# A change to a kernel

A Trainium2 kernel in raw Bass. Each change is traced through the code before it is run; then its result is given, and at the end why.

## The inputs

The reference program's inputs, by name, type and shape:

~~~text
L0_attn_x: float32 [2, 1024, 128]
L0_attn_Wq: float32 [128, 128]
L0_attn_bq: float32 [128]
L0_attn_Wk: float32 [128, 128]
L0_attn_bk: float32 [128]
L0_attn_Wv: float32 [128, 128]
L0_attn_bv: float32 [128]
L0_attn_Wp: float32 [128, 128]
L0_attn_bp: float32 [128]
L0_attn_rel_bias_table: float32 [32, 16]
L0_ffn_Wr: float32 [128, 8]
L0_ffn_norm_w: float32 [8, 128]
L0_ffn_Wg: float32 [8, 128, 256]
L0_ffn_Wu: float32 [8, 128, 256]
L0_ffn_Wd: float32 [8, 256, 128]
L0_ffn_f_norm: float32 [128]
L0_ffn_fWg: float32 [128, 64]
L0_ffn_fWu: float32 [128, 64]
L0_ffn_fWd: float32 [64, 128]
~~~

## The kernel

This version passes the check below. Parts that the changes do not touch are left out, as marked.

~~~python
from contextlib import ExitStack
import concourse.bass as bass
from concourse import mybir
F32 = mybir.dt.float32
BF16 = mybir.dt.bfloat16
U32 = mybir.dt.uint32
I32 = mybir.dt.int32
ALU = mybir.AluOpType
ACT = mybir.ActivationFunctionType
AX = mybir.AxisListType
P = 128
B, T, C = 2, 1024, 128
H, D = 16, 8
TPB = T // P
TT = B * TPB
HG = 4
NG = B * H // HG
CH = 4
NCH = TT // CH
CW = CH * P
NB = 32
NV = 3 * P
QK_ROWS = 9 * D
M_ROW = QK_ROWS
VW = 32
E_NUM, FF, F4, CAP = 8, 256, 64, 512
STACK_IN = 6 * 16
WARM_FIRST, WARM_STACK, WARM_SLOTS = 8, 8, 32
NBUF = 3
PBUF = 4
ROW = C + 4
SCALE = float(D) ** -0.5
LN_EPS, RMS_EPS = 1e-5, 1e-6
FAR = 1.0e6
BIG = 3.0e38
UNITS = [(0, 0), (0, 1), (0, 2), (0, 3), (1, 0), (1, 4), (1, 1), (1, 5), (1, 2), (1, 6), (1, 3), (1, 7)]
NU = len(UNITS)
SUNITS = [(0, (0, 1, 2, 3))] + [(t, hs) for t in (1, 2, 3) for hs in ((0, 1), (2, 3))] \
    + [(t, (g,)) for t in (4, 5, 6, 7) for g in range(HG)]
AV_LAG = 3
AV_AT = [0, 3, 1, 0, 4, 4, 3, 2, 3, 4, 3, 2]
Y_AT = (10, 4)
S_AT = [0, 0, 2, 3, 5, 7, 12, 13, 18, 21, 24, 25, 28, 30, 32, 34, 38, 40, 41, 44, 46, 48, 50]
M_AT = 58
def first_col(qb, kt):
    return max(0, kt - CH * qb) * P
def near(qb, kt):
    lo, hi = max(kt, CH * qb), min(kt + 2, CH * qb + CH)
    return (lo - CH * qb) * P, (hi - CH * qb) * P, (lo - kt) * P
NEAR = [n for n, u in enumerate(UNITS) if near(*u)[0] < near(*u)[1]]
NN = len(NEAR)
def s_offset(t, k):
    return k * (t + 1) * P if t < 2 else k * 512
SPANS = [(0, TPB), (TPB, TT)]
SPAN_ENDS = {end // CH - 1: i for i, (_, end) in enumerate(SPANS)}
SPAN_STARTS = {first: i for i, (first, _) in enumerate(SPANS)}
TOKENS_AT = {0: [("A", 0), ("A", 1)], 1: [("B", 0), ("B", 1)], 5: [("C", 0), ("C", 1)], 6: [("D", 0)],
             9: [("A", 2), ("X", 0), ("E", 0)], 10: [("NEAR", 10)], 11: [("NEAR", 11), ("B", 2)]}
LAST_NEAR = [10, 11]
N_FLIP = H * 2 * P // 512
TOKENS_LAST = [("A", 3), ("B", 3), ("F", 0), ("F", 1), ("C", 2), ("C", 3), ("D", 1), ("X", 1), ("E", 1),
               ("F", 2), ("F", 3), ("G", 0), ("G", 1), ("G", 2), ("G", 3)]
def exp_plan(last):
    out = []
    for u in range(NU):
        back = -1 if u < AV_LAG else 0
        tile = (u - AV_LAG) % NU
        items = [("ST", u, g) for g in range(HG)]
        av = [("AV", tile, back)]
        if tile == NU - 1 or tile == CH - 1:
            av.append(("EVAC", 1 if tile == NU - 1 else 0, back))
        items[AV_AT[u]:AV_AT[u]] = av
        if u == Y_AT[1]:
            items.append(("Y", 1, -1))
        if u == Y_AT[0] - 2 * last:
            items.append(("Y", 0, 0))
        out += items
    return out
def plan(prev, do_s, do_t, last):
    out = []
    for n, item in enumerate(exp_plan(last) + [None]):
        if do_s:
            out += [("S", su) for su in range(len(SUNITS)) if S_AT[su] == n]
            if n == M_AT:
                out.append(("M",))
        if n % 6 == 5 and n // 6 < N_FLIP and not do_t:
            out.append(("FLIP", n // 6))
        if item and do_t and (prev or item[0] == "ST" or item[-1] == 0):
            out.append(item)
        if last and item and item[0] == "ST" and item[2] == HG - 1:
            out += TOKENS_AT.get(item[1], [])
    if last:
        out += [("AV", t, 0) for t in range(NU - AV_LAG, NU)] + [("EVAC", 1, 0), ("Y", 1, 0)]
    return out
def positive(v):
    return not isinstance(v, int) or v > 0
def layer_kernel(nc, x, Wq, bq, Wk, bk, Wv, bv, Wp, bp, table, Wr, norm_w, Wg, Wu, Wd, f_norm,
                 fWg, fWu, fWd, c_wide, c_onehot, c_mask, c_rows, c_ones, out):
    ctx = ExitStack()
    with ctx:
        def sb(name, shape, dt=F32):
            return ctx.enter_context(nc.sbuf_tensor(name, shape, dt))
        def sem(name):
            return ctx.enter_context(nc.semaphore(name))
        q_parts = nc.dram_tensor("q_parts", [NG, 3, D, HG * T], BF16, kind="Internal")
        k_parts = nc.dram_tensor("k_parts", [NG, 3, D, HG * T], BF16, kind="Internal")
        g_vec = nc.dram_tensor("g_vec", [H, NV], F32, kind="Internal")
        r_vec = nc.dram_tensor("r_vec", [H, NV], BF16, kind="Internal")
        slots = nc.dram_tensor("slots", [E_NUM * CAP, ROW], F32, kind="Internal")
        ps_slot = ctx.enter_context(nc.psum_tensor("ps_slot", [P, 2, 1024], F32))
        ps_st = ctx.enter_context(nc.psum_tensor("ps_st", [P, 3, 512], F32))
        ps_av = ctx.enter_context(nc.psum_tensor("ps_av", [P, 512], F32))
        wide = sb("wide", [P, 2 * T + 5 * P + E_NUM + TT])
        cos_t, sin_t = wide[:, 0:T], wide[:, T:2 * T]
        ident = wide[:, 2 * T:2 * T + P]
        below = wide[:, 2 * T + P:2 * T + 2 * P]
        swap = wide[:, 2 * T + 2 * P:2 * T + 4 * P]
        flip = wide[:, 2 * T + 4 * P:2 * T + 5 * P]
        expert_no = wide[:, 2 * T + 5 * P:2 * T + 5 * P + E_NUM]
        token_no = wide[:, 2 * T + 5 * P + E_NUM:2 * T + 5 * P + E_NUM + TT]
        onehot = sb("onehot", [NB, 2 * NV])
        vmask = sb("vmask", [H, 2, NV])
        tab = sb("tab", [NB, H])
        ident_b = sb("ident_b", [P, P], BF16)
        flip_b = sb("flip_b", [P, P], BF16)
        below_b = sb("below_b", [P, P], BF16)
        ones_b = sb("ones_b", [P, P], BF16)
        x_sb = sb("x_sb", [P, TT, C])
        w_attn = sb("w_attn", [P, 8, C])
        bcol = sb("bcol", [P, 2])
        bcol_perm = sb("bcol_perm", [P, 4])
        bv_row = sb("bv_row", [P, C])
        bp_row = sb("bp_row", [P, C])
        stats = sb("stats", [P, TT, 6])
        mv = sb("mv", [P, TT, 2])
        rstd = sb("rstd", [P, 2, TT])
        newton = sb("newton", [P, 4, TT])
        q_stack = sb("q_stack", [P, NBUF, HG, T], BF16)
        k_stack = sb("k_stack", [P, NBUF, HG, T], BF16)
        v_all = sb("v_all", [P, NG, TPB * HG * D])
        v_grp = sb("v_grp", [P, NBUF, TPB, HG, VW])
        f_all = sb("f_all", [P, H * 2 * P])
        b_all = sb("b_all", [P, H * 2 * P], BF16)
        f_grp = sb("f_grp", [P, NBUF, HG, 2 * P])
        b_grp = sb("b_grp", [P, NBUF, HG, 2 * P], BF16)
        probs = sb("probs", [P, PBUF, HG, 512])
        neg_max = sb("neg_max", [P, HG, TPB])
        max_rest = sb("max_rest", [P, HG * TPB])
        max_parts = sb("max_parts", [P, 3, HG * TPB], BF16)
        max_rows = sb("max_rows", [3 * HG * TPB, P], BF16)
        y_raw = sb("y_raw", [P, 2, 512])
        y_rcp = sb("y_rcp", [P, 2, CH, HG])
# ... lines 153 to 171 left out
        def stack_floats(st, buf, n):
            return st[:, buf, :, :].rearrange("p g t -> p (g t)").bitcast(F32).rearrange("p (e f) -> p e f", e=n)
        wg_all, wu_all = stack_floats(q_stack, 2, E_NUM), stack_floats(k_stack, 2, E_NUM)
        wd_all = stack_floats(k_stack, 0, 2 * E_NUM)
        def col(i, n=1):
            return small[:, i * TT:(i + n) * TT].rearrange("p (t k) -> p t k", k=n)
# ... lines 178 to 290 left out
        def step_args(i):
            return [(2 + 3 * i + j, (2 + j) % NBUF, i + (2 + j) // NBUF) for j in range(3)]
        def slot_base(s):
            if isinstance(s, int) and s < 2:
                return 24 * s
            return 26 * s - 3
        def base_parity(s):
            return slot_base(s) % 2 if isinstance(s, int) else 1
        def flip_bank(j):
            return ps_st[:, j % 4, :] if j % 4 < 3 else ps_av[:, :]
        def load_tiles(eng, dst, vec):
            src = bass.AP(tensor=vec, offset=0, ap=[[1, P], [NV, H], [1, 2 * P]])
            eng.dma_start(dst[:, :].rearrange("p (h c) -> p h c", h=H), src).then_inc(toep_in, 16)
        def load_group(eng, dst, src, n, buf, sems):
            w = HG * 2 * P
            eng.dma_start(dst[:, buf, :, :].rearrange("p g c -> p (g c)"),
                          src[:, bass.ds((n % (H // HG)) * w, w)]).then_inc(sems[buf], 16)
        @block.sync
        def _(sp):
            for c in range(NCH):
                sp.dma_start(x_sb[:, c * CH:(c + 1) * CH, :], x_tiles[:, c * CH:(c + 1) * CH, :]).then_inc(x_in[c], 16)
                if c == 1:
                    for i, w in enumerate((Wq, Wk, Wv, Wp)):
                        sp.dma_start(w_attn[:, i, :], w[:, :]).then_inc(w_in, 16)
            def store_parts(c):
                for i, dst in enumerate((q_parts, k_parts)):
                    sp.wait_ge(part_lo, 2 * c + i + 1)
                    for a in range(3):
                        n0, tok = (c // 2) * 4, (c % 2) * CW
                        ap = bass.AP(tensor=dst, offset=(n0 * 3 + a) * HG * D * T + tok,
                                     ap=[[3 * HG * D * T, 4], [T, HG * D], [1, CW]])
                        sp.dma_start(ap, part_f[i][c % 2][:, a, :]).then_inc(parts_out[i][c % 2], 16)
# ... lines 323 to 340 left out
            def load_stack(n, buf):
                for a in range(3):
                    sp.dma_start(q_stack[24 * a:24 * a + 24, buf, :, :].rearrange("p g t -> p (g t)"),
                                 bass.AP(tensor=q_parts, offset=n * (3 * HG * D * T) + a * (HG * D * T),
                                         ap=[[0, 3], [HG * T, D], [1, HG * T]])).then_inc(stack_in[buf], 16)
                sp.dma_start(k_stack[0:QK_ROWS, buf, :, :].rearrange("p g t -> p (g t)"),
                             bass.AP(tensor=k_parts, offset=n * (3 * HG * D * T),
                                     ap=[[0, 3], [HG * T, 3 * D], [1, HG * T]])).then_inc(stack_in[buf], 16)
                sp.dma_start(q_stack[M_ROW:M_ROW + 3, buf, :, :].rearrange("p g t -> p (g t)").bitcast(F32),
                             c_ones[3:6, 0:HG * T // 2]).then_inc(stack_in[buf], 16)
                load_group(sp, b_grp, b_all, n, buf, stack_in)
# ... lines 352 to 365 left out
            def step(s, buf, fill, more=True):
                if more:
                    if positive(48 * (s - 1)):
                        sp.wait_ge(near_done, NN * (s - 1))
                        sp.sem_inc(stack_free, 1)
                    load_stack((s + 1) % NG, (buf + 1) % NBUF)
                    load_group(sp, f_grp, f_all, s + 1, (buf + 1) % NBUF, factors_in)
                sp.wait_ge(mrows_sb, s + 1)
                sp.dma_start(q_stack[M_ROW:M_ROW + 3, buf, :, :].rearrange("a g (t p) -> a (g t) p", p=P),
                             max_rows[:, :]).then_inc(mrows_in, 16)
# ... lines 376 to 384 left out
            def load_slots(e, i):
                src = slots[bass.ds(e * CAP, CAP), :].rearrange("(p j) c -> p j c", j=4)
                sp.dma_start(slot_in[i], src).then_inc(es_in[i], 16)
# ... lines 388 to 392 left out
            def more_slots(e, i):
                sp.wait_ge(ewt_done, 2 * (e - 1))
                sp.sem_inc(slots_free, 1)
                load_slots(e, i)
# ... lines 397 to 400 left out
        def _(pool):
# ... lines 402 to 431 left out
            def step(s, buf, fill, last=False):
                fbuf = (buf - 1) % NBUF
                pool.wait_ge(factors_in[fbuf], 16 * (fill + 1))
                for r, u in enumerate(NEAR):
                    if last and u in LAST_NEAR:
                        continue
                    qb, kt = UNITS[u]
                    lo, hi, fo = near(qb, kt)
                    pr = probs[:, u % PBUF, :, lo:hi]
                    pool.wait_ge(exp_done, 48 * (s - 1) + HG * (u + 1))
                    if fo == 0:
                        diag = probs[:, u % PBUF, :, lo:lo + P]
                        pool.sem_inc(tile_seen, 1)
                        pool.affine_select(out=diag, in_=diag, compare_op=ALU.is_ge, fill=0.0, base=0,
                                           pattern=[[0, HG], [1, P]], channel_multiplier=-1).then_inc(masked, 1)
                        pool.wait_ge(masked, TPB * (s - 1) + kt + 1)
                    pool.tensor_tensor(pr, pr, f_grp[:, fbuf, :, fo:fo + hi - lo], ALU.mult).then_inc(near_done, 1)
            step(1, 1, 0)
            with pool.Fori(0, 2) as i:
                for j, (s, buf, _) in enumerate(step_args(i)):
                    step(s, buf, i + (1 + j) // NBUF)
            step(NG, NG % NBUF, (NG - 1) // NBUF, last=True)
# ... lines 454 to 463 left out
            def add_rows(e, i):
                pool.wait_ge(eo_done, 5 * (e + 1))
                if positive(e):
                    pool.wait_ge(added, 64 * e)
                    pool.sem_inc(add_turn, 1)
                for j in range(4):
                    pool.indirect_dma_start(out[:, :], bass.IndirectOffsetOnAxis(ap=e_tok[:, i, j:j + 1], axis=0),
                                            e_out[i][:, j, :], None, bounds_check=B * T + CAP - 1,
                                            oob_is_err=True, compute_op=ALU.add).then_inc(added, 16)
# ... lines 473 to 479 left out
        def _(act):
# ... lines 481 to 488 left out
            def copy_xnT(c):
                act.wait_ge(xnT_ps, c + 1)
                if c >= 2:
                    act.wait_ge(v_ps, c - 1)
                act.activation(xnT[c % 2], ps_av[:, :], ACT.Copy).then_inc(xnT_sb, 1)
# ... lines 494 to 507 left out
            def copy_v(n, buf):
                act.activation(v_grp[:, buf, :, :, 0:D],
                               v_all[:, bass.ds(n, 1), :].rearrange("p a (t g d) -> p (a t) g d", g=HG, d=D),
                               ACT.Copy).then_inc(v_copied, 1)
            def token_exp(b):
                act.wait_ge(ex_ready, b + 1)
                part = col(16, 9)[:, SPANS[b][0]:SPANS[b][1], :]
                act.activation(part, part, ACT.Exp).then_inc(ex_done, 1)
            def step(s, buf, fill, prev=True, do_s=True, last=False):
                for what in plan(prev, do_s, True, last):
                    if what[0] == "X":
                        token_exp(what[1])
                    if what[0] == "M":
                        copy_v(s, buf)
                    if what[0] == "ST":
                        u, g = what[1:]
                        qb, kt = UNITS[u]
                        c0 = first_col(qb, kt)
                        if g == 0 and (u >= PBUF or positive(NU * (s - 1))):
                            act.wait_ge(av_done, NU * (s - 1) + u - PBUF + 1)
                        n = HG * u + g
                        act.wait_ge(scores, 48 * (s - 1) + n + 1)
                        act.activation(probs[:, u % PBUF, g, c0:512], ps_st[:, n % 3, c0:512], ACT.Exp,
                                       scale=SCALE).then_inc(exp_done, 1)
                    if what[0] == "EVAC":
                        qb, back = what[1:]
                        act.wait_ge(av_done, NU * (s + back) - (NU - 4 if qb == 0 else 0))
                        old = 2 * (s + back - 1) + (1 if qb else -1)
                        if positive(old):
                            act.wait_ge(y_rcp_done, old)
                        act.activation(y_raw[:, qb, :], ps_av[:, :], ACT.Copy).then_inc(y_evac, 1)
# ... lines 539 to 556 left out
            step(NG, NG % NBUF, 0, do_s=False, last=True)
            for kind, c in TOKENS_LAST:
                if kind == "X":
                    token_exp(c)
                elif kind == "F":
                    act.wait_ge(fgu_ps, c + 1)
                    if c >= 2:
                        act.wait_ge(f_act_done, c - 1)
                    act.activation(tmp_g[0:F4, c % 2, :], ps_st[0:F4, 2 * (c % 2), :], ACT.Gelu).then_inc(f_gelu, 1)
            def turned(e, i):
                act.wait_ge(eT_ps, e + 1)
                if positive(e - 1):
                    act.wait_ge(gu_ps, 2 * (e - 1))
                act.activation(slotT[i], ps_slot[:, 0, i * 512:(i + 1) * 512], ACT.Copy).then_inc(eT_sb, 1)
            def gelu(e, c):
                act.wait_ge(gu_ps, 2 * e + c + 1)
                if positive(2 * e + c - 1):
                    act.wait_ge(e_gated, 2 * e + c - 1)
                act.activation(tmp_g[:, c, :], ps_st[:, c, :], ACT.Gelu).then_inc(e_gelu, 1)
# ... lines 576 to 594 left out
        def _(pe):
            def keep_warm(n):
                some = wide[:, 2 * T:2 * T + 2 * P].bitcast(BF16)
                with pe.Fori(0, n):
                    pe.matmul(ps_av[:, :], ones_b[:, :], some, start=True, stop=True)
# ... lines 600 to 612 left out
            def turn_xn(c):
                pe.wait_ge(xn_done, CH * (c + 1))
                if c >= 1:
                    pe.wait_ge(xnT_sb, c)
                for t in range(CH):
                    mm = pe.transpose(ps_av[:, t * P:(t + 1) * P], xn[c % 2][:, t, :], ident)
                mm.then_inc(xnT_ps, 1)
# ... lines 620 to 636 left out
            def s_unit(s, buf, k, slot, su):
                t, heads = SUNITS[su]
                w = (t + 1) * P
                if positive(k - 1):
                    pe.wait_ge(slot_used, k - 1)
                for j, g in enumerate(heads):
                    o = s_offset(t, j)
                    b0 = max(0, (t - 1) * P)
# ... lines 645 to 655 left out
            def token_unit(what, k, slot):
                kind, c = what
                unit_at[what] = k
                pe.wait_ge(slot_used, k - 1)
                if kind == "A":
                    if c >= 2:
                        pe.wait_ge(slot_used, unit_at["Y", c % 2] + 1)
                    for t in range(CH):
                        mm = pe.transpose(ps_slot[:, slot, t * P:(t + 1) * P],
                                          y_all[:, c * CH + t, :, :].rearrange("p a c -> p (a c)"), ident)
                elif kind == "B":
                    pe.wait_ge(slot_used, unit_at["A", c] + 1)
                    for t in range(CH):
                        mm = pe.matmul(ps_slot[:, slot, t * P:(t + 1) * P], yT[c % 2][:, t * P:(t + 1) * P],
                                       w_attn[:, 3, :], start=True, stop=True)
                elif kind == "C":
                    pe.wait_ge(u_done, CH * (c + 1))
                    for t in range(CH):
                        mm = pe.transpose(ps_slot[:, slot, t * P:(t + 1) * P], u_rows[:, c * CH + t, 0:C], ident)
                elif kind == "D":
                    first, end = SPANS[c]
                    for t in range(end - first):
                        tile = first + t
                        if tile % CH == 0:
                            pe.wait_ge(slot_used, unit_at["C", tile // CH] + 1)
                        mm = pe.matmul(ps_slot[:, slot, t * E_NUM:(t + 1) * E_NUM], uT[:, tile * P:(tile + 1) * P],
                                       router[:, :], start=True, stop=True)
                else:
                    pe.wait_ge(sel_done, c + 1)
                    first, end = SPANS[c]
                    w = (end - first) * E_NUM
                    pe.matmul(ps_slot[:, slot, 0:w], below_b[:, :], sel_b[:, first * E_NUM:end * E_NUM],
                              start=True, stop=False)
                    for t in range(1, end):
                        lo = max(first, t)
                        mm = pe.matmul(ps_slot[:, slot, (lo - first) * E_NUM:w], ones_b[:, :],
                                       sel_b[:, (lo - t) * E_NUM:(end - t) * E_NUM], start=False, stop=(t == end - 1))
                mm.then_inc(slot_full, 1)
            def step(s, buf, fill, prev=True, do_s=True, do_t=True, last=False):
# ... lines 695 to 699 left out
                for what in plan(prev, do_s, do_t, last):
                    if what[0] == "ST":
# ... lines 702 to 709 left out
                        pe.matmul(ps_st[:, n % 3, c0:512], k_stack[:, tbuf, g, kt * P:(kt + 1) * P],
                                  q_stack[:, tbuf, g, qb * 512 + c0:qb * 512 + 512],
                                  start=True, stop=True).then_inc(scores, 1)
                    elif what[0] == "AV":
                        u, back = what[1:]
                        qb, kt = UNITS[u]
# ... lines 716 to 718 left out
                        if last and back == 0 and u in LAST_NEAR:
                            pe.wait_ge(last_near_done, LAST_NEAR.index(u) + 1)
                        elif u in NEAR:
                            pe.wait_ge(near_done, NN * n + NEAR.index(u) + 1)
                        else:
                            pe.wait_ge(exp_done, 48 * n + HG * (u + 1))
                        if u in (0, 4) and positive(2 * n + (u == 4)):
                            pe.wait_ge(y_evac, 2 * n + (1 if u == 4 else 0))
                        if u == 0:
                            pe.wait_ge(v_copied, n + 1)
                        for g in range(HG):
                            mm = pe.matmul(ps_av[32 * g:32 * g + VW, c0:512], v_grp[:, vb, kt, g, :],
                                           probs[:, u % PBUF, g, c0:512], start=(u in (0, 4)), stop=(u in (3, 11)),
                                           skip_group_check=True)
                        mm.then_inc(av_done, 1)
                    elif what[0] == "FLIP":
                        j = what[1]
                        if j >= 4:
                            pe.wait_ge(flip_sb, j - 3)
                        pe.matmul(flip_bank(j), flip, f_all[:, j * 512:(j + 1) * 512], start=True, stop=True).then_inc(flip_ps, 1)
                    elif what[0] == "S":
                        s_unit(s, buf, k + n_slot, (slot + n_slot) % 2, what[1])
                        n_slot += 1
                    elif what[0] == "Y":
                        qb, back = what[1:]
                        if last and back == 0:
                            unit_at["Y", qb] = k + n_slot
                        pe.wait_ge(y_evac, 2 * (s - 1 + back) + qb + 1)
                        pe.wait_ge(slot_used, k + n_slot - 1)
                        for t in range(CH):
                            mm = pe.transpose(ps_slot[:, (slot + n_slot) % 2, t * P:(t + 1) * P],
                                              y_raw[:, qb, t * P:(t + 1) * P], ident)
                        mm.then_inc(slot_full, 1)
                        n_slot += 1
                    elif what[0] in "ABCDE":
                        token_unit(what, k + n_slot, (slot + n_slot) % 2)
                        n_slot += 1
                    elif what[0] == "M":
                        pe.wait_ge(msplit, 4 * (s + 1))
                        pe.wait_ge(slot_used, k + n_slot - 1)
                        pe.transpose(ps_slot[0:3 * HG * TPB, (slot + n_slot) % 2, 0:P // 2].bitcast(BF16),
                                     max_parts[:, :, :].rearrange("p a n -> p (a n)"), ident_b[:, :]).then_inc(slot_full, 1)
                        n_slot += 1
                return k + n_slot
            pe.wait_ge(rope_half, 4 * NCH)
            pe.wait_ge(v_done, NCH)
            pe.wait_ge(vec_done, 2)
            pe.wait_ge(toep_in, 32)
            pe.wait_ge(ones_in, 16)
            pe.wait_ge(xnT_sb, NCH)
            keep_warm(WARM_STACK)
            step(0, 0, 0, prev=False, do_t=False)
            pe.wait_ge(flip_sb, N_FLIP)
            step(1, 1, 0, prev=False)
            with pe.Fori(0, 2) as i:
                for a in step_args(i):
                    step(*a)
            k = step(NG, NG % NBUF, 0, do_s=False, last=True)
            for what in TOKENS_LAST:
                kind, c = what
                if kind == "F":
                    if c == 0:
                        pe.wait_ge(fw_done, 1)
                        pe.wait_ge(exp_done, 48 * NG)
                        pe.wait_ge(y_evac, 2 * NG)
                        pe.wait_ge(slot_used, unit_at["C", 1] + 1)
                    if c >= 2:
                        pe.wait_ge(f_act_done, c - 1)
                    up = ps_st[0:F4, 1, :] if c % 2 == 0 else ps_av[0:F4, :]
                    pe.matmul(ps_st[0:F4, 2 * (c % 2), :], fw[:, 0:F4], uT[:, c * CW:(c + 1) * CW], start=True, stop=True)
                    pe.matmul(up, fw[:, F4:2 * F4], uT[:, c * CW:(c + 1) * CW], start=True, stop=True).then_inc(fgu_ps, 1)
                elif kind == "G":
                    pe.wait_ge(slot_used, k)
                    pe.wait_ge(f_act_done, c + 1)
                    for t in range(CH):
                        tile = c * CH + t
                        mm = pe.matmul(ps_slot[:, tile // 8, (tile % 8) * C:(tile % 8 + 1) * C],
                                       f_act[c][0:F4, t * P:(t + 1) * P], fw[0:F4, 2 * F4:2 * F4 + C],
                                       start=True, stop=True)
                    mm.then_inc(f_ps, 1)
                elif kind != "X":
                    token_unit(what, k, k % 2)
                    k += 1
            def turn(e, i, n):
                pe.wait_ge(es_in[i], 16 * (n + 1))
                if positive(e - 1):
                    pe.wait_ge(eT_sb, e - 1)
                for j in range(4):
                    mm = pe.transpose(ps_slot[:, 0, i * 512 + j * P:i * 512 + (j + 1) * P], slot_in[i][:, j, 0:C], ident)
                mm.then_inc(eT_ps, 1)
            def gate_up(e, i, c):
                pe.wait_ge(eT_sb, e + 1)
                pe.wait_ge(ew_done, 2 * (e + 1))
                if positive(2 * e + c - 1):
                    pe.wait_ge(e_gated, 2 * e + c - 1)
                pe.matmul(ps_st[:, c, :], wgu[i][:, c * P:(c + 1) * P], slotT[i], start=True, stop=True)
                up = ps_st[:, 2, :] if c == 0 else ps_av[:, :]
                pe.matmul(up, wgu[i][:, FF + c * P:FF + (c + 1) * P], slotT[i], start=True,
                          stop=True).then_inc(gu_ps, 1)
            def down(e, i):
                pe.wait_ge(e_gated, 2 * (e + 1))
                for j in range(4):
                    for c in range(2):
                        mm = pe.matmul(ps_slot[:, 1, i * 512 + j * C:i * 512 + (j + 1) * C],
                                       gated[i][:, c, j * P:(j + 1) * P],
                                       wd_all[:, bass.ds(2 * e + c, 1), :].rearrange("p a c -> p (a c)"),
                                       start=(c == 0), stop=(c == 1))
                mm.then_inc(eo_ps, 1)
            keep_warm(WARM_SLOTS)
            pe.wait_ge(base_done, TT // 2)
            turn(0, 0, 0)
            gate_up(0, 0, 0)
            turn(1, 1, 0)
            gate_up(0, 0, 1)
            pe.wait_ge(base_done, TT)
            with pe.Fori(0, E_NUM // 2 - 1) as k:
                gate_up(2 * k + 1, 1, 0)
                down(2 * k, 0)
                turn(2 * k + 2, 0, k + 1)
                gate_up(2 * k + 1, 1, 1)
                gate_up(2 * k + 2, 0, 0)
                down(2 * k + 1, 1)
                turn(2 * k + 3, 1, k + 1)
                gate_up(2 * k + 2, 0, 1)
            gate_up(E_NUM - 1, 1, 0)
            down(E_NUM - 2, 0)
            gate_up(E_NUM - 1, 1, 1)
            down(E_NUM - 1, 1)
        @block.vector
        def _(dve):
            dve.wait_ge(c_in, 48)
            dve.tensor_copy(ident_b[:, :], ident).then_inc(const_b, 1)
            dve.tensor_copy(flip_b[:, :], flip).then_inc(const_b, 1)
            dve.tensor_copy(below_b[:, :], below).then_inc(const_b, 1)
            own = [0]
            def after(ins):
                own[0] += 1
                ins.then_inc(in_order, 1)
                dve.wait_ge(in_order, own[0])
            def rsqrt(dst, v, t):
                after(dve.tensor_scalar(dst.bitcast(U32), v.bitcast(U32), 1, None, ALU.logical_shift_right))
                after(dve.tensor_scalar(dst.bitcast(I32), dst.bitcast(I32), -1.0, float(0x5F3759DF), ALU.mult, ALU.add))
                for _ in range(3):
                    after(dve.tensor_tensor(t, dst, dst, ALU.mult))
                    after(dve.scalar_tensor_tensor(out=t, in0=t, scalar=-0.5, in1=v, op0=ALU.mult, op1=ALU.mult))
                    after(dve.scalar_tensor_tensor(out=dst, in0=t, scalar=1.5, in1=dst, op0=ALU.add, op1=ALU.mult))
            stat_count = [0]
            def norm_stats(src, tiles):
                for t in tiles:
                    dve.bn_stats(stats[:, t, :], src[:, t, :]).then_inc(st_done, 1)
                stat_count[0] += len(tiles)
                dve.wait_ge(st_done, stat_count[0])
                for t in tiles:
                    dve.bn_aggr(mv[:, t, :], stats[:, t, :]).then_inc(mv_done, 1)
                dve.wait_ge(mv_done, stat_count[0])
            def first_norm(tiles):
                norm_stats(x_sb, tiles)
                r, n = slice(tiles[0], tiles[-1] + 1), len(tiles)
                after(dve.tensor_scalar(newton[:, 0, 0:n], mv[:, r, 1], LN_EPS, None, ALU.add))
                rsqrt(rstd[:, 0, r], newton[:, 0, 0:n], newton[:, 1, 0:n])
            def normalise(c):
                if c >= 2:
                    dve.wait_ge(xnT_ps, c - 1)
                for t in range(CH):
                    tile = c * CH + t
                    dve.tensor_scalar(xn[c % 2][:, t, :], x_sb[:, tile, :], mv[:, tile, 0:1], rstd[:, 0, tile:tile + 1],
                                      ALU.subtract, ALU.mult).then_inc(xn_done, 1)
            dve.wait_ge(x_in[0], 16)
            dve.wait_ge(x_in[1], 16)
            first_norm(range(TPB))
            normalise(0)
            normalise(1)
# ... lines 891 to 897 left out
            dve.wait_ge(x_in[3], 16)
            first_norm(range(TPB, TT))
            dve.wait_ge(bswap_sb, 1)
            dve.wait_ge(rope_in, 32)
# ... lines 902 to 924 left out
            def step(s, buf, fill, prev=True, do_s=True, do_t=True, last=False):
                k, slot = slot_base(s), base_parity(s)
                n_slot, n_max = 0, 0
                for what in plan(prev, do_s, do_t, last):
                    if what[0] == "NEAR":
                        u = what[1]
                        lo, hi, fo = near(*UNITS[u])
                        dve.wait_ge(exp_done, 48 * (s - 1) + HG * (u + 1))
                        pr = probs[:, u % PBUF, :, lo:hi]
                        dve.scalar_tensor_tensor(out=pr, in0=pr, scalar=BIG,
                                                 in1=f_grp[:, (buf - 1) % NBUF, :, fo:fo + hi - lo],
                                                 op0=ALU.min, op1=ALU.mult).then_inc(last_near_done, 1)
                    if what[0] not in "SYMABCDE":
                        continue
                    here = (slot + n_slot) % 2
                    if what[0] in "ABCDE":
                        token_unit(what, k + n_slot, here)
                    elif what[0] == "S":
                        t, heads = SUNITS[what[1]]
                        w = (t + 1) * P
                        pitch = s_offset(t, 1)
                        src = ps_slot[:, here, 0:pitch * len(heads)].rearrange("p (g w) -> p g w", w=pitch)[:, :, 0:w] \
                            if len(heads) > 1 else ps_slot[:, here, 0:w]
                        dve.wait_ge(slot_full, k + n_slot + 1)
                        dve.tensor_reduce(neg_max[:, heads[0]:heads[-1] + 1, t], src, AX.X, ALU.max,
                                          negate=True).then_inc(slot_used, 1)
                        n_max += 1
                        if n_max == len(SUNITS):
                            flat = neg_max[:, :, :].rearrange("p g t -> p (g t)")
                            dve.wait_ge(slot_used, k + n_slot + 1)
                            dve.tensor_copy(max_parts[:, 0, :], flat).then_inc(msplit, 1)
                            dve.wait_ge(msplit, 4 * s + 1)
                            dve.tensor_tensor(max_rest[:, :], flat, max_parts[:, 0, :], ALU.subtract).then_inc(msplit, 1)
                            dve.wait_ge(msplit, 4 * s + 2)
                            dve.tensor_copy(max_parts[:, 1, :], max_rest[:, :]).then_inc(msplit, 1)
                            dve.wait_ge(msplit, 4 * s + 3)
                            dve.tensor_tensor(max_parts[:, 2, :], max_rest[:, :], max_parts[:, 1, :],
                                              ALU.subtract).then_inc(msplit, 1)
                    elif what[0] == "M":
                        dve.wait_ge(slot_full, k + n_slot + 1)
                        if positive(16 * s):
                            dve.wait_ge(mrows_in, 16 * s)
                        dve.tensor_copy(max_rows[:, :], ps_slot[0:3 * HG * TPB, here, 0:P // 2].bitcast(BF16))\
                           .then_inc(mrows_sb, 1)
                        dve.wait_ge(mrows_sb, s + 1)
                        dve.sem_inc(slot_used, 1)
                    else:
                        qb, back = what[1:]
                        n = s - 1 + back
                        src = ps_slot[:, here, 0:512].rearrange("p (t g c) -> p t g c", t=CH, g=HG)
                        dve.wait_ge(slot_full, k + n_slot + 1)
                        dve.reciprocal(y_rcp[:, qb, :, :], src[:, :, :, D]).then_inc(y_rcp_done, 1)
                        dve.wait_ge(y_rcp_done, 2 * n + qb + 1)
                        hg = n % (H // HG)
                        dst = y_all[:, bass.ds((n // (H // HG)) * TPB + CH * qb, CH), bass.ds(hg, 1), :]
                        rc = y_rcp[:, qb, :, :].rearrange("p t (g a) -> p t g a", a=1)
                        rc = bass.AP(tensor=rc.tensor, offset=rc.offset, ap=[list(a) for a in rc.ap[:-1]] + [[0, D]])
                        dve.tensor_tensor(dst.rearrange("p t a (g d) -> p t (a g) d", g=HG), src[:, :, :, 0:D], rc,
                                          ALU.mult).then_inc(slot_used, 1)
                    n_slot += 1
                return k + n_slot
            def wide_col(a, n):
                return bass.AP(tensor=a.tensor, offset=a.offset, ap=[list(d) for d in a.ap[:-1]] + [[0, n]])
            RINV, W1, W2, S1, OVF, IDX1, IDX2, BASE1, BASE2, POS1, POS2, O1, O2, SUM = range(14)
            EXPS, ONE1, ONE2, LG = 16, 25, 33, 41
            def token_unit(what, k, slot):
                kind, c = what
                src = ps_slot[:, slot, 0:CW]
                dve.wait_ge(slot_full, k + 1)
                if kind == "A":
                    dve.tensor_copy(yT[c % 2], src).then_inc(slot_used, 1)
                elif kind == "B":
                    x_c = x_sb[:, c * CH:(c + 1) * CH, :]
                    dve.wait_ge(xb_done, 1)
                    dve.tensor_tensor(x_c, src.rearrange("p (t c) -> p t c", t=CH), x_c, ALU.add).then_inc(slot_used, 1)
                    dve.wait_ge(slot_used, k + 1)
                    norm_stats(x_sb, range(c * CH, (c + 1) * CH))
                    if c in SPAN_ENDS:
                        second_norm(*SPANS[SPAN_ENDS[c]])
                elif kind == "C":
                    dve.tensor_copy(uT[:, c * CW:(c + 1) * CW], src).then_inc(slot_used, 1)
                elif kind == "D":
                    choose(c, k, ps_slot[:, slot, 0:(SPANS[c][1] - SPANS[c][0]) * E_NUM])
                    if c == 1:
                        probabilities(c)
                else:
                    if c == 0:
                        probabilities(c)
                    positions(c, k, ps_slot[:, slot, 0:(SPANS[c][1] - SPANS[c][0]) * E_NUM])
            def second_norm(first, end):
                r, n = slice(first, end), end - first
                v, t = newton[:, 0:2, 0:n], newton[:, 2:4, 0:n]
                dve.tensor_scalar(v[:, 0, :], mv[:, r, 1], LN_EPS, None, ALU.add)
                after(dve.tensor_scalar(v[:, 1, :], mv[:, r, 1], 1.0 + RMS_EPS, LN_EPS * RMS_EPS, ALU.mult, ALU.add))
                rsqrt(rstd[:, :, r], v, t)
                for i in range(first, end):
                    dve.tensor_scalar(u_rows[:, i, 0:C], x_sb[:, i, :], mv[:, i, 0:1], rstd[:, 1, i:i + 1],
                                      ALU.subtract, ALU.mult).then_inc(u_done, 1)
                rinv = small[:, RINV * TT:(RINV + 1) * TT][:, r]
                after(dve.tensor_tensor(t[:, 0, :], rstd[:, 0, r], rstd[:, 1, r], ALU.mult))
                after(dve.tensor_tensor(rinv, t[:, 0, :], v[:, 1, :], ALU.mult))
            def views(b):
                r = slice(*SPANS[b])
                return (lambda i: small[:, i * TT:(i + 1) * TT][:, r],
                        lambda i: small[:, i * TT:(i + 1) * TT][:, r].rearrange("p (t a) -> p t a", a=1),
                        lambda i: col(i, 8)[:, r, :])
            def choose(b, k, logits):
                arr, arr3, arr8 = views(b)
                r = slice(*SPANS[b])
                ins = dve.tensor_tensor(arr8(LG), logits.rearrange("p (t e) -> p t e", e=E_NUM),
                                        wide_col(arr3(RINV), E_NUM), ALU.mult)
                ins.then_inc(slot_used, 1)
                dve.wait_ge(slot_used, k + 1)
                first, end = SPANS[b]
                for t in range(first, end):
                    ins = dve.max(mx8[:, t, :], arr8(LG)[:, t - first, :])
                after(ins)
                for t in range(first, end):
                    ins = dve.max_index(ix8[:, t, :], mx8[:, t, :], arr8(LG)[:, t - first, :])
                ex = col(EXPS, 9)[:, r, :]
                dve.tensor_tensor(ex[:, :, 0:8], arr8(LG), wide_col(mx8[:, r, 0:1], E_NUM), ALU.subtract)
                after(dve.tensor_tensor(ex[:, :, 8:9], mx8[:, r, 1:2], mx8[:, r, 0:1], ALU.subtract))
                dve.sem_inc(ex_ready, 1)
                dve.tensor_copy(arr3(IDX1), ix8[:, r, 0:1])
                after(dve.tensor_copy(arr3(IDX2), ix8[:, r, 1:2]))
                eno = bass.AP(tensor=expert_no.tensor, offset=expert_no.offset,
                              ap=[list(expert_no.ap[0]), [0, end - first], [1, E_NUM]])
                dve.tensor_tensor(arr8(ONE1), wide_col(arr3(IDX1), E_NUM), eno, ALU.is_equal)
                after(dve.tensor_tensor(arr8(ONE2), wide_col(arr3(IDX2), E_NUM), eno, ALU.is_equal))
                dve.tensor_tensor(sel_b[:, first * E_NUM:end * E_NUM].rearrange("p (t e) -> p t e", e=E_NUM),
                                  arr8(ONE1), arr8(ONE2), ALU.add).then_inc(sel_done, 1)
                urow = u_rows[:, r, :]
                for idx_i in (IDX1, IDX2):
                    dve.tensor_scalar(arr(idx_i + 2), arr(idx_i), float(CAP), None, ALU.mult)
                dve.tensor_copy(urow[:, :, C + 2:C + 3], arr3(IDX1))
                dve.tensor_copy(urow[:, :, C + 3:C + 4], token_no[:, r].rearrange("p (t a) -> p t a", a=1))
            def probabilities(b):
                arr, arr3, arr8 = views(b)
                r = slice(*SPANS[b])
                dve.wait_ge(ex_done, b + 1)
                after(dve.tensor_reduce(arr(SUM), col(EXPS, 9)[:, r, 0:8], AX.X, ALU.add))
                after(dve.reciprocal(arr(W1), arr(SUM)))
                after(dve.tensor_tensor(arr3(W2), col(EXPS, 9)[:, r, 8:9], arr3(W1), ALU.mult))
            def positions(b, k, counts):
                arr, arr3, arr8 = views(b)
                r = slice(*SPANS[b])
                pos = counts.rearrange("p (t e) -> p t e", e=E_NUM)
                dve.tensor_tensor(arr8(ONE1), arr8(ONE1), pos, ALU.mult)
                after(dve.tensor_tensor(arr8(ONE2), arr8(ONE2), pos, ALU.mult))
                dve.sem_inc(slot_used, 1)
                dve.tensor_reduce(arr(POS1), arr8(ONE1), AX.X, ALU.add)
                after(dve.tensor_reduce(arr(POS2), arr8(ONE2), AX.X, ALU.add))
                dve.tensor_scalar(arr(O1), arr(POS1), float(CAP), None, ALU.is_ge)
                dve.tensor_scalar(arr(O2), arr(POS2), float(CAP), None, ALU.is_ge)
                dve.tensor_tensor(arr(BASE1), arr(BASE1), arr(POS1), ALU.add)
                after(dve.tensor_tensor(arr(BASE2), arr(BASE2), arr(POS2), ALU.add))
                dve.tensor_tensor(arr(OVF), arr(O1), arr(O2), ALU.max)
                dve.scalar_tensor_tensor(out=slot_no[:, 0, r], in0=arr(O1), scalar=FAR, in1=arr(BASE1),
                                         op0=ALU.mult, op1=ALU.add)
                after(dve.scalar_tensor_tensor(out=slot_no[:, 1, r], in0=arr(O2), scalar=FAR, in1=arr(BASE2),
                                               op0=ALU.mult, op1=ALU.add))
                urow = u_rows[:, r, :]
                for n, w_i in enumerate((W1, W2)):
                    ins = dve.scalar_tensor_tensor(out=urow[:, :, C + n:C + n + 1], in0=arr3(OVF), scalar=0.0,
                                                   in1=arr3(w_i), op0=ALU.is_equal, op1=ALU.mult)
                after(ins)
                dve.sem_inc(rows_ready, 1)
            step(0, 0, 0, prev=False, do_t=False)
            step(1, 1, 0, prev=False)
            with dve.Fori(0, 2) as i:
                for a in step_args(i):
                    step(*a)
            dve.wait_ge(v_copied, NG)
            dve.wait_ge(factors_in[(NG - 1) % NBUF], 16 * ((NG - 1) // NBUF + 1))
            dve.wait_ge(fw_in, 48)
            dve.wait_ge(late_in, 64)
            dve.tensor_scalar(fw[:, 0:2 * F4], fw[:, 0:2 * F4], fn_col[:, 0:1], None, ALU.mult).then_inc(fw_done, 1)
            k = step(NG, NG % NBUF, 0, do_s=False, last=True)
            for what in TOKENS_LAST:
                if what[0] in "ABCDE":
                    token_unit(what, k, k % 2)
                    k += 1
            def arr(i):
                return small[:, i * TT:(i + 1) * TT]
            def arr3(i):
                return small[:, i * TT:(i + 1) * TT].rearrange("p (t a) -> p t a", a=1)
            def fallback_act(c):
                dve.wait_ge(f_gelu, c + 1)
                up = ps_st[0:F4, 1, :] if c % 2 == 0 else ps_av[0:F4, :]
                dve.tensor_tensor(f_act[c][0:F4, :], tmp_g[0:F4, c % 2, :], up, ALU.mult).then_inc(f_act_done, 1)
            for c in (0, 1):
                fallback_act(c)
            after(dve.tensor_tensor(arr3(S1), u_rows[:, :, C:C + 1], u_rows[:, :, C + 1:C + 2], ALU.add))
            after(dve.tensor_scalar(arr(S1), arr(S1), 1.0, None, ALU.add))
            after(dve.tensor_tensor(arr(S1), arr(S1), arr(RINV), ALU.mult))
            for t in range(TT):
                dve.scalar_tensor_tensor(out=x1[:, t, :], in0=u_rows[:, t, 0:C], scalar=arr(S1)[:, t:t + 1],
                                         in1=x1[:, t, :], op0=ALU.mult, op1=ALU.add).then_inc(base1, 1)
                if t in (CH, 2 * CH):
                    fallback_act(1 + t // CH)
            dve.wait_ge(f_ps, NCH)
            for t in range(TT):
                dve.wait_ge(base1, t + 1)
                dve.scalar_tensor_tensor(out=x1[:, t, :], in0=ps_slot[:, t // 8, (t % 8) * C:(t % 8 + 1) * C],
                                         scalar=arr(OVF)[:, t:t + 1], in1=x1[:, t, :], op0=ALU.mult,
                                         op1=ALU.add).then_inc(base_done, 1)
            def fold_norm(e, i):
                if positive(e - 1):
                    dve.wait_ge(gu_ps, 2 * (e - 1))
                for half, src in ((0, wg_all), (1, wu_all)):
                    dve.tensor_scalar(wgu[i][:, half * FF:(half + 1) * FF],
                                      src[:, bass.ds(e, 1), :].rearrange("p a f -> p (a f)"),
                                      e_norm[:, bass.ds(e, 1)], None, ALU.mult).then_inc(ew_done, 1)
            def weights_of_rows(e, i, n):
                dve.wait_ge(es_in[i], 16 * (n + 1))
                dve.wait_ge(eT_ps, e + 1)
                if positive(e - 1):
                    dve.wait_ge(eo_done, 5 * (e - 1))
                a1, a2 = slot_in[i][:, :, C], slot_in[i][:, :, C + 1]
                dve.tensor_copy(e_row_tok[:, i, :], slot_in[i][:, :, C + 3]).then_inc(ewt, 1)
                dve.tensor_scalar(e_wt[:, i, 0, :], slot_in[i][:, :, C + 2], expert_no[:, bass.ds(e, 1)], None,
                                  ALU.is_equal).then_inc(ewt, 1)
                dve.tensor_tensor(e_wt[:, i, 1, :], a1, a2, ALU.subtract).then_inc(ewt, 1)
                dve.wait_ge(ewt, 3 * e + 3)
                dve.tensor_tensor(e_wt[:, i, 2, :], e_wt[:, i, 0, :], e_wt[:, i, 1, :], ALU.mult).then_inc(ewt_done, 1)
                dve.wait_ge(ewt_done, 2 * e + 1)
                dve.tensor_tensor(e_wt[:, i, 2, :], e_wt[:, i, 2, :], a2, ALU.add).then_inc(ewt_done, 1)
                dve.wait_ge(ewt_done, 2 * e + 2)
            def gate(e, i, c):
                dve.wait_ge(e_gelu, 2 * e + c + 1)
                up = ps_st[:, 2, :] if c == 0 else ps_av[:, :]
                dve.tensor_tensor(gated[i][:, c, :], tmp_g[:, c, :], up, ALU.mult).then_inc(e_gated, 1)
            def scale_rows(e, i):
                dve.wait_ge(eo_ps, e + 1)
                if positive(e - 1):
                    dve.wait_ge(added, 64 * (e - 1))
                dve.tensor_copy(e_tok[:, i, :], e_row_tok[:, i, :]).then_inc(eo_done, 1)
                for j in range(4):
                    dve.tensor_scalar(e_out[i][:, j, :], ps_slot[:, 1, i * 512 + j * C:i * 512 + (j + 1) * C], e_wt[:, i, 2, j:j + 1], None,
                                      ALU.mult).then_inc(eo_done, 1)
            dve.wait_ge(ew_in, 48)
            fold_norm(0, 0)
            fold_norm(1, 1)
            weights_of_rows(0, 0, 0)
            gate(0, 0, 0)
            weights_of_rows(1, 1, 0)
            gate(0, 0, 1)
            fold_norm(2, 0)
            gate(1, 1, 0)
            scale_rows(0, 0)
            gate(1, 1, 1)
            weights_of_rows(2, 0, 1)
            fold_norm(3, 1)
            gate(2, 0, 0)
            scale_rows(1, 1)
            gate(2, 0, 1)
            weights_of_rows(3, 1, 1)
# ... lines 1182 to 1211 left out
    def bucket(n):
        big = 16 + int(math.log(max(n, 1) / 16) / math.log(8) * 16) if n >= 16 else n
        return min(big, NB - 1)
# ... lines 1215 to 1230 left out
_INS = ["L0_attn_x", "L0_attn_Wq", "L0_attn_bq", "L0_attn_Wk", "L0_attn_bk", "L0_attn_Wv", "L0_attn_bv",
        "L0_attn_Wp", "L0_attn_bp", "L0_attn_rel_bias_table", "L0_ffn_Wr", "L0_ffn_norm_w", "L0_ffn_Wg",
        "L0_ffn_Wu", "L0_ffn_Wd", "L0_ffn_f_norm", "L0_ffn_fWg", "L0_ffn_fWu", "L0_ffn_fWd"]
def kernel(**inputs):
# ... lines 1235 to 1240 left out
    for name, a in [(n, inputs[n]) for n in _INS] + list(shape_constants().items()):
        a = _np.ascontiguousarray(a)
        arrays[f"in_{name}_dram"] = a
        args.append(nc.dram_tensor(f"in_{name}_dram", a.shape, _mybir.dt.from_np(a.dtype), kind="ExternalInput").ap())
    args.append(nc.dram_tensor("out_0_dram", (B * T + CAP, C), _mybir.dt.float32, kind="ExternalOutput").ap())
# ... lines 1246 to 1249 left out
~~~

## The check

Each version is built for the chip and then run in the instruction-level simulator with its race detector on. The run must end, and the outputs must be finite and agree with the reference within bounds. A version can fail by a data race, a semaphore race, a deadlock, NaN or inf, wrong values, a read of memory that it has not written, or a refusal by the build. The simulator fills memory that was never written with NaN and refuses most reads of bytes that still belong to an earlier tile.

## Change 1, to the kernel above

~~~diff
--- before.py
+++ after.py
@@ -51,14 +51,14 @@
 NN = len(NEAR)
 def s_offset(t, k):
     return k * (t + 1) * P if t < 2 else k * 512
-SPANS = [(0, TPB), (TPB, TT)]
-SPAN_ENDS = {end // CH - 1: i for i, (_, end) in enumerate(SPANS)}
+SPANS = [(0, TPB), (TPB, TPB + CH), (TPB + CH, TT)]
 SPAN_STARTS = {first: i for i, (first, _) in enumerate(SPANS)}
 TOKENS_AT = {0: [("A", 0), ("A", 1)], 1: [("B", 0), ("B", 1)], 5: [("C", 0), ("C", 1)], 6: [("D", 0)],
              9: [("A", 2), ("X", 0), ("E", 0)], 10: [("NEAR", 10)], 11: [("NEAR", 11), ("B", 2)]}
 LAST_NEAR = [10, 11]
 N_FLIP = H * 2 * P // 512
-TOKENS_LAST = [("A", 3), ("B", 3), ("F", 0), ("F", 1), ("C", 2), ("C", 3), ("D", 1), ("X", 1), ("E", 1),
+TOKENS_LAST = [("A", 3), ("N", 1), ("B", 3), ("C", 2), ("D", 1), ("X", 1), ("F", 0), ("N", 2), ("E", 1),
+               ("F", 1), ("C", 3), ("D", 2), ("X", 2), ("E", 2),
                ("F", 2), ("F", 3), ("G", 0), ("G", 1), ("G", 2), ("G", 3)]
 def exp_plan(last):
     out = []
@@ -796,7 +796,7 @@
                                        f_act[c][0:F4, t * P:(t + 1) * P], fw[0:F4, 2 * F4:2 * F4 + C],
                                        start=True, stop=True)
                     mm.then_inc(f_ps, 1)
-                elif kind != "X":
+                elif kind in "ABCDE":
                     token_unit(what, k, k % 2)
                     k += 1
             def turn(e, i, n):
@@ -999,13 +999,13 @@
                     dve.tensor_tensor(x_c, src.rearrange("p (t c) -> p t c", t=CH), x_c, ALU.add).then_inc(slot_used, 1)
                     dve.wait_ge(slot_used, k + 1)
                     norm_stats(x_sb, range(c * CH, (c + 1) * CH))
-                    if c in SPAN_ENDS:
-                        second_norm(*SPANS[SPAN_ENDS[c]])
+                    if c == 1:
+                        second_norm(*SPANS[0])
                 elif kind == "C":
                     dve.tensor_copy(uT[:, c * CW:(c + 1) * CW], src).then_inc(slot_used, 1)
                 elif kind == "D":
                     choose(c, k, ps_slot[:, slot, 0:(SPANS[c][1] - SPANS[c][0]) * E_NUM])
-                    if c == 1:
+                    if c >= 1:
                         probabilities(c)
                 else:
                     if c == 0:
@@ -1101,7 +1101,9 @@
             dve.tensor_scalar(fw[:, 0:2 * F4], fw[:, 0:2 * F4], fn_col[:, 0:1], None, ALU.mult).then_inc(fw_done, 1)
             k = step(NG, NG % NBUF, 0, do_s=False, last=True)
             for what in TOKENS_LAST:
-                if what[0] in "ABCDE":
+                if what[0] == "N":
+                    second_norm(*SPANS[what[1]])
+                elif what[0] in "ABCDE":
                     token_unit(what, k, k % 2)
                     k += 1
             def arr(i):
~~~

### Trace

1. The hunks, in order.
   - Constants: `SPANS` becomes (0,8), (8,12), (12,16). `SPAN_ENDS` goes. `SPAN_STARTS` becomes {0:0, 8:1, 12:2}.
   - `TOKENS_LAST`: new order, with two `N` items and new D/X/E items.
   - PE tail: `elif kind in "ABCDE"` instead of `kind != "X"`.
   - DVE `token_unit`: `second_norm` runs inside B only for c == 1, over `SPANS[0]`. `probabilities` runs inside D for every c >= 1.
   - DVE tail: `N` calls `second_norm(*SPANS[what[1]])`.
   - Touched, among others: `newton`, `rstd`, `u_rows`, `small`, `sel_b`, `uT`, both `ps_slot` slots, `ps_st`, `ps_av`, and semaphores slot_full, slot_used, u_done, sel_done, ex_ready, ex_done, rows_ready, fgu_ps.

2. Do PE and DVE still agree on unit numbers? With k the value returned by the last step, PE counts A3=k, B3=k+1, C2=k+2, D1=k+3, E1=k+4, C3=k+5, D2=k+6, E2=k+7. N, X, F and G do not count on PE. DVE counts only under `elif what[0] in "ABCDE"`, and N takes the first branch, so the eight numbers match and `k % 2` matches. ACT's loop handles only X and F, so N falls through there. G waits `slot_used, k` with k advanced by eight, and DVE increments once for each of the eight units.

3. Are the statistics ready before each norm? N1 reads `mv[:, 8:12, 1]`. `("B", 2)` in `TOKENS_AT[11]` runs `norm_stats` over 8..11 and waits mv_done before N1. N2 reads tiles 12..15, filled by B3's `norm_stats`, earlier in the list. B1 handles tiles 0..7 as before. Every tile is normalised once, so u_done totals 8+4+4 = 16.

4. u_done thresholds: C2 waits `CH * 3` = 12, reached by N1. C3 waits 16, reached by N2. DVE issues N1 before B3 and N2 before E1. PE reaches C2 only after B3, and C3 only after E1. Neither wait needs something DVE does later than the matching N.

5. Is there a cycle between DVE, ACT and PE with `probabilities(1)` inside D1 and now `probabilities(2)` inside D2? DVE blocks on `ex_done >= 2`. ACT's first item after the step is now X1, which waits `ex_ready >= 2`, and `choose` raises that before `probabilities` is called. For D2, DVE waits ex_done 3. ACT must finish F0 and F1 first; these need fgu_ps 1 and 2. On PE both precede C3. F0 waits fw_done, exp_done 48*NG, y_evac 2*NG and C1's consumption, all produced before. F1 stands after E1, which needs sel_done 2 (raised by `choose(1)`, before its `probabilities`) and `slot_used` k+3, meaning units through C2. So F1 proceeds without anything from D2.
   PE's F2 waits f_act_done 1, which DVE gives after E2. PE has issued E2 before F2, so that closes. ACT's F2 waits the same value, after X2.

6. Are PSUM slots reused too early? Unit k+4 (E1) takes the slot of C2. Its wait `slot_used >= k+3` covers C2's copy. C3 reuses D1's slot and waits k+4, covering the logits read. D2 reuses E1's slot, waiting k+5; E1's `sem_inc(slot_used)` stands after `after(...)` of the second read of counts, which the in-order vector queue completes after the first. E2 at k+7 waits k+6, which covers C3. Each slot is two whole banks, so DVE and PE are on different banks while a neighbour unit is open.
   F0 writes `ps_st` banks 0 and 1, F1 bank 2 and `ps_av`. F2 and F3 overwrite them only after f_act_done 1 and 2, as their indices still demand.

7. The counts in E with a shorter span: E1 has first=8, end=12, w=32. The opening matmul covers columns 0..31 with start. For t=1, lo=8, `sel_b` tiles 7..10. For t=8, tiles 0..3. For t=9, lo=9, output 8..31, tiles 0..2. For t=11, output 24..31, tile 0, stop. Output and operand widths agree each time. Thus each tile receives every earlier tile once. E2 with first=12 ends at t=15, tile 0. The prefix includes tiles 8..11, written by `choose(1)` well before sel_done 3. While E1 reads tiles 0..11, `choose(2)` writes tiles 12..15 only.
   Sub-ranges accumulate correctly: the Trainium skill's PSUM page says a first matmul clears the bank's bits and later ones add where the bit is set, and the opening write covers all w columns.

8. Could a reordered DVE read see stale data? `newton` is reused by N1 and N2. `second_norm` finishes with `after(rinv)`, so its temporaries are done before another norm begins. The first unsynchronised `tensor_scalar` into v[:,0] is followed by an `after` instruction; the PSUM page states a strict FIFO queue for VectorE, and the later completion closes it. `rstd`, RINV and `u_rows` ranges are disjoint by span.
   In `choose`, the writes to BASE1/BASE2 and `u_rows` columns C+2, C+3 have no own wait. For c >= 1 `probabilities` follows with three `after` calls. W1 and W2 are waited before `positions` reads them. For span 0, E0's unchanged branch does the work. `positions(2)` therefore has its probabilities from D2, and no span is done twice.

9. `uT` consumers: F0 and F1 use chunks 0 and 1 under the C1 wait. F2 and F3 use chunks 2 and 3. D1 waits `unit_at["C",2]+1` at tile 8, D2 waits `unit_at["C",3]+1` at tile 12, both earlier on PE. D2's own waits are keyed on tile % 4, and 12 qualifies. The router and logit widths are 32, inside a bank. `second_norm` on four columns makes [P,2,4] views of the same kind as before, legal on VectorE.

10. `rows_ready` now rises three times, after E0, E1 and E2. The Pool lines that wait on it and use `SPAN_STARTS` are left out, so their form is not guessed at; the printed dictionary supplies 0, 1, 2 for starts 0, 8, 12. Increments follow `after`, so each announced span's rows are complete. N2 and later work writes other tiles than those announced. Definitions of `x1`, `tmp_g`, `f_act` and `u_rows` are also left out, and no printed line shows an overlap.

11. Are ACT's earlier X1 and later gelu safe? X1 touches tiles 8..11 of EXPS; the Gelu of F0 writes `tmp_g` after fgu_ps 1. PE completes matmuls in program order, so all AV reads precede that signal. X2 touches tiles 12..15 after ex_ready 3.

12. Weighing: no printed line yields a fault. The riskiest change is D's inner wait on ex_done with F0/F1 ahead of X2 on ACT. It is closed by PE issuing F1 before C3 and by `choose` raising ex_ready and sel_done on its own. The remaining doubt lies in the left-out Pool scatter and in the storage aliases. The forecast is a pass.

Verdict before the run: it passes the check (chance of passing: 87 in 100).

### Result

The version passed the check.

## Why change 1 passed

A near version deadlocked:

~~~text
DeadlockException: Deadlock detected!
simulate(): machine quiescent with 35 timeline(s) still parked — deadlock:
  core 0 I-1922: parked on SemWait { wait: SyncWait { sync_type: semaphore, id: 166, ant_name: Some("ex_ready"), wait_mode: sem_ge_imm, wait_value: Some(2), wait_reg: None }, receive_overhead_ns: 8 }
  core 0 I-211: parked on SemWait { wait: SyncWait { sync_type: semaphore, id: 180, ant_name: Some("dispatched"), wait_mode: sem_ge_imm, wait_value: Some(512), wait_reg: None }, receive_overhead_ns: 0 }
[cut]
~~~

From that version to this one:

~~~diff
--- before.py
+++ after.py
@@ -797,5 +797,5 @@
                                        start=True, stop=True)
                     mm.then_inc(f_ps, 1)
-                elif kind != "X":
+                elif kind in "ABCDE":
                     token_unit(what, k, k % 2)
                     k += 1
~~~

The new `("N", 1)` and `("N", 2)` entries are work for the vector engine alone, but the tensor engine walks the same `TOKENS_LAST`. It could most easily break there, and `elif kind in "ABCDE":` keeps it right: N issues nothing and takes no unit number, matching the vector loop, where N calls `second_norm` without advancing k.

The near version kept `elif kind != "X":`. N then enters `token_unit`, whose final `else` is meant for E. For `("N", 1)` it runs `pe.wait_ge(sel_done, c + 1)`, a wait for 2. The second `sel_done` increment comes from `choose(1)` under D1. The vector engine first needs B3's `slot_full`, which the tensor engine would issue only after N. That is a cycle.

The message shows the consequence: a wait on `ex_ready` for 2, matching ACT's X1, since `choose(1)` also raises `ex_ready`. The wait on `dispatched` for 512 is likely downstream. The tensor engine's own park is not in the printed part, so its place is likely rather than shown.

The deciding rule is in the code: every list entry must be skipped or matched on each engine that walks it. A simulator pass says nothing about chip timing.

The trace in hindsight. The forecast was right. Step 2 decided it: N does not count on the tensor engine, and the vector engine takes N in its own branch, so the eight unit numbers match. It did not spell out that the old condition would have sent N into the E branch; the near run shows that.

Step 9 is false in "The router and logit widths are 32": each D matmul writes `E_NUM` = 8 columns, and only the four tiles together make 32. The conclusion stands.

Step 10 rests partly on left-out Pool lines for `rows_ready`, and steps 10 and 12 leave storage aliases open. The pass shows no fault there in this run; it does not show those lines.

To carry over. When a new kind of entry joins a list that several engines walk, run each engine's dispatch on it: a catch-all `!=` or `else` can give it another kind's waits, while a unit count must advance on both sides or neither.
